# A change to a kernel

A Trainium2 kernel in raw Bass. Each change is traced through the code before it is run; then its result is given, and at the end why.

## The inputs

The reference program's inputs, by name, type and shape:

~~~text
x: float32 [8192, 128]
adj: float32 [8192, 8192]
L0_gnn_W: float32 [128, 128]
L0_gnn_B: float32 [128]
L0_ffn_gate_w: float32 [128, 16]
L0_ffn_gate_b: float32 [16]
L0_ffn_w1: float32 [16, 128, 256]
L0_ffn_b1: float32 [16, 256]
L0_ffn_w2: float32 [16, 256, 128]
L0_ffn_b2: float32 [16, 128]
L0_ffn_gamma: float32 [128]
L0_ffn_beta: float32 [128]
~~~

## The kernel

This version passes the check below. Parts that the changes do not touch are left out, as marked.

~~~python
import math
import concourse.bass as bass
from concourse import mybir
from contextlib import ExitStack
F32 = mybir.dt.float32
I32 = mybir.dt.int32
U32 = mybir.dt.uint32
ALU = mybir.AluOpType
ACT = mybir.ActivationFunctionType
AX = mybir.AxisListType
P = 128
EPS = 1e-5
TINY = 1e-18
PEAK = math.exp(-2.0)
def gnn_moe_kernel(nc, x, adj, gnn_w, gnn_b, gate_w, gate_b, w1, b1, w2, b2, gamma, beta, out):
    N, D = x.shape
    E, _, F = w1.shape
    FT = F // P
    K = 2
    TB = 4
    ROWS = TB * P
    GROUPS = N // ROWS
    JC = 512
    CHUNKS = N // JC
    RING = 8
    PAIRS = JC // (2 * P)
    PPG = CHUNKS * PAIRS
    STEPS = GROUPS * PPG
    WSLOTS = 3
    TSLOTS = 3
    X_PARTS = RING // 2
    BEHIND = 2
    PARTS_OF = GROUPS // X_PARTS
    SQUARE_LEAD, LOG_LEAD, MASK_LEAD = 2, 3, 4
    assert PAIRS == 2 and CHUNKS % RING == 0 and RING % 2 == 0
    BATCHES = (8, 6, 2)
    TILES = (2, 2, 1)
    UR = [t * P for t in TILES]
    UW = max(UR)
    FIRST = [sum(BATCHES[:b]) for b in range(len(BATCHES) + 1)]
    assert FIRST[-1] == GROUPS
    REGION = [n * ROWS + u for n, u in zip(BATCHES, UR)]
    BASE = [sum(E * r + u for r, u in zip(REGION[:b], UR)) for b in range(len(BATCHES) + 1)]
    UNITS = [K * n * ROWS // u + E for n, u in zip(BATCHES, UR)]
    UNIT0 = [sum(UNITS[:b]) for b in range(len(BATCHES) + 1)]
    NU = UNIT0[-1]
    MOST = max(UNITS)
    KB = K * TB
    W1, W2, B2, B1 = 0, F, F + FT * D, F + FT * D + D
    BLOB = B1 + FT
    adj_v = adj.rearrange("(g b p) j -> p g b j", b=TB, p=P)
    out_v = out.rearrange("(g b p) d -> p g b d", b=TB, p=P)
    x_v = x.rearrange("(t p) d -> p t d", p=P)
    rows_in = nc.dram_tensor("rows_in", [BASE[-1], D], F32).ap()
    rows_out = [nc.dram_tensor(f"rows_out{b}", [n * UR[b], D], F32).ap() for b, n in enumerate(UNITS)]
    y_kept = nc.dram_tensor("y_kept", [GROUPS, P, TB * D], F32).ap()
    ctx = ExitStack()
    with ctx:
        def sb(name, shape, dt=F32):
            return ctx.enter_context(nc.sbuf_tensor(name, shape, dt))
        def sem(name):
            return ctx.enter_context(nc.semaphore(name))
        chunk = sb("chunk", [P, RING, TB, JC])
        wT = sb("wT", [P, WSLOTS, 2 * ROWS])
        msg = sb("msg", [P, N // P, D])
        xs = sb("xs", [P, N // P, D])
        blobs = sb("blobs", [P, E, BLOB])
# ... lines 68 to 72 left out
        beta_bc = sb("beta_bc", [P, D])
        ident = sb("ident", [P, P])
        ones = sb("ones", [P, P])
        before = sb("before", [P, P])
        eps = sb("eps", [P, 1])
        zeros = sb("zeros", [P, UW // P * D])
        pool_carrier = sb("pool_carrier", [1, 3])
        iota_e = sb("iota_e", [P, E])
# ... lines 81 to 84 left out
        y = sb("y", [P, TB, D])
        yT = sb("yT", [P, ROWS])
        accT = yT
        stats = sb("stats", [P, TB, 6])
# ... lines 89 to 97 left out
        idxf = sb("idxf", [P, TB, K])
        dv = sb("dv", [P, TB])
        ed = sb("ed", [P, TB])
        share = sb("share", [P, N // P, K])
        hot = sb("hot", [P, K, TB, E])
        both = sb("both", [P, TB, E])
        rank = sb("rank", [P, TB, E])
        picked = sb("picked", [P, K, TB, E])
        rowf = sb("rowf", [P, K, TB])
        row_now = sb("row_now", [P, K, TB], I32)
        row_all = sb("row_all", [P, GROUPS, KB])
        row_back = sb("row_back", [P, GROUPS, KB], I32)
        nexts = sb("nexts", [P, E])
        ends = sb("ends", [1, len(BATCHES), E], I32)
        count = sb("count", [P, E])
        units_of = sb("units_of", [P, E])
        units_to = sb("units_to", [P, E])
        moves = sb("moves", [P, E])
        move = sb("move", [P, max(BATCHES) * KB])
        unit_e = sb("unit_e", [1, MOST])
        unit_s = sb("unit_s", [1, MOST])
        work = sb("work", [P, max(MOST * E, max(BATCHES) * KB * (E - 1))])
        e_tab = sb("e_tab", [1, NU], I32)
        r_tab = sb("r_tab", [1, NU], I32)
        SLOTS, RIN, RT, HT, RO, BACK, ZS, FIN = 4, 8, 3, 3, 4, 4, 3, 2
        ring = chunk[:, :, :, :].rearrange("p r b j -> p (r b j)")
        def carve(start, n, width):
            return [ring[:, start + i * width:start + (i + 1) * width] for i in range(n)]
        slots = carve(0, SLOTS, BLOB)
        RIN_AT = SLOTS * BLOB
        RT_AT = RIN_AT + RIN * UW
        HT_AT = RT_AT + RT * UW
        RO_AT = HT_AT + HT * FT * UW
        HALF = RING // 2 * TB * JC
        rin = carve(RIN_AT, RIN, UW)
        rT = carve(RT_AT, RT, UW)
        hT = carve(HT_AT, HT, FT * UW)
        ro = carve(RO_AT, RO, UW)
        assert RO_AT + RO * UW <= HALF
        back = [t.rearrange("p (k d) -> p k d", k=KB) for t in carve(HALF, BACK, KB * D)]
        zs = [t.rearrange("p (b d) -> p b d", b=TB) for t in carve(HALF + BACK * KB * D, ZS, ROWS)]
        fin = [t.rearrange("p (b d) -> p b d", b=TB) for t in carve(HALF + BACK * KB * D + ZS * ROWS, FIN, ROWS)]
        tp = [ctx.enter_context(nc.psum_tensor(f"tp{i}", [P, 2 * ROWS], F32)) for i in range(TSLOTS)]
        acc = ctx.enter_context(nc.psum_tensor("acc", [P, ROWS], F32))
        misc = ctx.enter_context(nc.psum_tensor("misc", [P, ROWS], F32))
        T_BANK, H_BANK, O_BANK = [tp[(STEPS - i) % TSLOTS] for i in (3, 2, 1)]
        t_bank = [T_BANK[:, i * ROWS:i * ROWS + UW] for i in range(2)]
        h_bank = [H_BANK[:, i * ROWS:i * ROWS + FT * UW] for i in range(2)]
        o_bank = [O_BANK[:, i * ROWS:i * ROWS + UW] for i in range(2)]
        loaded = [sem(f"chunk_loaded{i}") for i in range(RING)]
        gate_in = sem("gate_in")
        weights_in = sem("weights_in")
        x_in = sem("x_in")
        x_part = [sem(f"x_part{i}") for i in range(X_PARTS)]
        mean_full = sem("mean_full")
        centred = sem("centred")
        scaled = sem("scaled")
        masked = sem("masked")
        logged = sem("logged")
        inverted = sem("inverted")
        squared = sem("squared")
        turned = sem("turned")
        weighted = sem("weighted")
        added = sem("added")
        accT_out = sem("accT_out")
        blank = sem("blank")
        zeros_ok = sem("zeros_ok")
        const_ok = sem("const_ok")
        vec = sem("vector_step")
        mv_ready = sem("mv_ready")
        lnv_ready = sem("lnv_ready")
        guessed = sem("guessed")
        rs_ready = sem("rs_ready")
# ... lines 171 to 185 left out
        idx_ready = sem("idx_ready")
        rin_full = [sem(f"rin_full{i}") for i in range(RIN)]
        rin_turned = sem("rin_turned")
        rT_ready = sem("rT_ready")
        slot_full = sem("slot_full")
        hid_full = sem("hid_full")
        hT_ready = sem("hT_ready")
        o_full = sem("o_full")
        ro_ready = sem("ro_ready")
        ro_out = [sem(f"ro_out{i}") for i in range(RO)]
        back_in = [sem(f"back_in{i}") for i in range(BACK)]
        back_free = sem("back_free")
        z_in = [sem(f"z_in{i}") for i in range(ZS)]
        fin_ready = sem("fin_ready")
        stored = [sem(f"stored{i}") for i in range(FIN)]
        block = ctx.enter_context(nc.Block())
        AT_ONCE = 16
        GATE_DMAS, EXPERT_DMAS = 4, 4 + FT
        POOL_CONSTS = 7 + len(BATCHES)
        CONSTS = POOL_CONSTS + 1
        MISC = 4
        SETUP_MISC = 2
        def batch_at(i):
            return max(b for b in range(len(BATCHES)) if UNIT0[b] <= i)
        GATE_PACE = 1
        TABLE_AT, PADS_AT = 28, 47
        TAIL_TABLES = len(BATCHES) - 1
        COMBINE_WAIT, COMBINE_PACE, COMBINE_LONG = 8, 6, 10
        starts = []
        for b, n in enumerate(BATCHES):
            for _ in range(n):
                at = UNIT0[b + 1] + COMBINE_WAIT
                pace = COMBINE_PACE if starts and UR[batch_at(starts[-1])] > P else COMBINE_LONG
                starts.append(max(at, starts[-1] + pace) if starts else at)
        LAST = starts[-1] + COMBINE_LONG + 2
        def batch_of(u):
            return max(b for b in range(len(BATCHES)) if UNIT0[b] <= u)
        def row(t):
            return t.rearrange("(a d) -> a d", a=1).partition_broadcast(P)
        def rows(t, g):
            return t[:, g * TB:(g + 1) * TB, :] if len(t.shape) == 3 else t[:, g * TB:(g + 1) * TB]
        @block.sync
        def _(sp):
            def load(g, c):
                sp.dma_start(chunk[:, c % RING, :, :],
                             adj_v[:, g, :, c * JC:(c + 1) * JC]).then_inc(loaded[c % RING], 16)
# ... lines 232 to 239 left out
            expert_parts = ((blobs[:, :, W1:W1 + F], w1.rearrange("e h f -> h e f")),
                            (blobs[:, :, W2:W2 + D], w2[:, 0:P, :].rearrange("e f h -> f e h")),
                            (blobs[:, :, W2 + D:W2 + 2 * D], w2[:, P:2 * P, :].rearrange("e f h -> f e h")),
                            *[(blobs[:, :, B1 + t:B1 + t + 1], b1[:, t * P:(t + 1) * P].rearrange("e p -> p e").unsqueeze(2))
                              for t in range(FT)],
                            (blobs[:, :, B2:B2 + D],
                             b2.rearrange("(a e) d -> a e d", a=1).partition_broadcast(P).rearrange("p a e d -> p (a e) d")))
            def load_gate_weights():
                for dst, src in ((gws[:, :], gate_w), (gb_bc[:, :], row(gate_b)),
                                 (gamma_bc[:, :], row(gamma)), (beta_bc[:, :], row(beta))):
                    sp.dma_start(dst, src).then_inc(gate_in, 16)
            def load_expert_part(i):
                dst, src = expert_parts[i]
                with nc.allow_non_contiguous_dma(reason="the columns of the hidden bias, once"):
                    sp.dma_start(dst, src).then_inc(weights_in, 16)
            def store_y(g):
                sp.wait_ge(ln_ready, g + 1)
                sp.dma_start(y_kept[g, :, :], y[:, :, :].rearrange("p b d -> p (b d)")).then_inc(y_stored, 16)
            region_ends, unit_rows = {}, {}
            def pad(b, e):
                if e == 0:
                    sp.wait_ge(ends_ready, b + 1)
                    sp.wait_ge(zeros_ok, 2)
                    _, values = nc.values_load_multi_w_load_instructions(
                        ends[0:1, b, :], engines=[mybir.EngineType.SP], min_val=0, max_val=BASE[-1] - UW,
                        skip_runtime_bounds_check_because="a region's start plus the rows counted in it")
                    region_ends.update(zip(range(E), values))
                sp.dma_start(rows_in[bass.ds(region_ends[e], UR[b]), :].rearrange("(p t) d -> p (t d)", t=TILES[b]),
                             zeros[:, 0:UR[b]]).then_inc(padded, 16)
            for g in range(GROUPS):
                for c in range(CHUNKS):
                    if g == GROUPS - 1 and c + RING >= CHUNKS:
                        break
                    sp.wait_ge(turned, (g * CHUNKS + c + 1) * PAIRS)
                    n = c + RING
                    load(g + n // CHUNKS, n % CHUNKS)
                    if g == 0 and c == CHUNKS // 2:
                        load_gate_weights()
                    if g == 1 and c % 2 == 0 and c // 2 < EXPERT_DMAS:
# ... lines 279 to 285 left out
            def load_rows(u):
# ... lines 287 to 298 left out
                if u >= RIN:
                    sp.wait_ge(rin_turned, u - RIN + 1)
                sp.dma_start(rin[u % RIN][:, 0:UR[b]],
                             rows_in[bass.ds(unit_rows[u], UR[b]), :].rearrange("(p t) d -> p (t d)", t=TILES[b])
                             ).then_inc(rin_full[u % RIN], 16)
            def store_rows(u):
                b = batch_of(u)
                sp.wait_ge(ro_ready, u + 1)
                at = (u - UNIT0[b]) * UR[b]
                sp.dma_start(rows_out[b][at:at + UR[b], :].rearrange("(p t) d -> p (t d)", t=TILES[b]),
                             ro[u % RO][:, 0:UR[b]]).then_inc(ro_out[u % RO], 16)
            def load_z(g):
                if g == 0:
                    sp.wait_ge(y_stored, (GROUPS - 1) * 16)
                if g == GROUPS - 1:
                    sp.wait_ge(y_stored, GROUPS * 16)
                if g >= ZS:
                    sp.wait_ge(fin_ready, g - ZS + 1)
                sp.dma_start(zs[g % ZS].rearrange("p b d -> p (b d)"), y_kept[g, :, :]).then_inc(z_in[g % ZS], 16)
            def store_out(g):
                sp.wait_ge(fin_ready, g + 1)
                sp.dma_start(out_v[:, g, :, :], fin[g % FIN]).then_inc(stored[g % FIN], 16)
            sp.wait_ge(turned, (GROUPS - 1) * PPG + PPG - RING // 2 * PAIRS)
            for u in range(RIN):
                load_rows(u)
            sp.wait_ge(turned, STEPS)
            for i in range(LAST + 2):
                if 1 <= i <= NU:
                    store_rows(i - 1)
                if i + RIN < NU:
                    load_rows(i + RIN)
                if i == 9 * GATE_PACE:
                    store_y(GROUPS - 1)
                if 0 <= i - PADS_AT < E:
                    pad(len(BATCHES) - 1, i - PADS_AT)
                for g in range(GROUPS):
                    if i == starts[g] - COMBINE_PACE:
                        load_z(g)
                    if i == starts[g] + COMBINE_LONG + 1:
                        store_out(g)
            for i in range(FIN):
                sp.wait_ge(stored[i], GROUPS // FIN * 16)
        @block.gpsimd
        def _(pool):
            pool.memset(ident[:, :], 0.0).then_inc(blank, 1)
            pool.memset(before[:, :], 1.0).then_inc(blank, 1)
            pool.memset(ones[:, :], 1.0).then_inc(const_ok, 1)
            pool.memset(eps[:, :], EPS).then_inc(const_ok, 1)
            pool.wait_ge(blank, 2)
            pool.affine_select(out=ident[:, :], in_=ident[:, :], compare_op=ALU.not_equal, fill=1.0,
                               base=0, pattern=[[-1, P]], channel_multiplier=1).then_inc(const_ok, 1)
            pool.affine_select(out=before[:, :], in_=before[:, :], compare_op=ALU.is_gt, fill=0.0,
# ... lines 351 to 366 left out
            def carry():
                pool.tensor_tensor(pool_carrier[0:1, 0:1], pool_carrier[0:1, 1:2], pool_carrier[0:1, 2:3],
                                   ALU.mult).then_inc(carried, 1)
            for g in range(GROUPS):
# ... lines 371 to 374 left out
                for k in range(K):
                    for b in range(TB):
                        pool.indirect_dma_start(
                            rows_in, bass.IndirectOffsetOnAxis(row_now[:, k, b:b + 1].bitcast(U32), 0),
                            y[:, b, :], None).then_inc(scattered, 16)
            def results_there(b):
                for i in range(RO):
                    pool.wait_ge(ro_out[i], UNIT0[b + 1] // RO * 16)
            for b, n in enumerate(BATCHES):
                for g in range(FIRST[b], FIRST[b + 1]):
                    pool.wait_ge(carried, GROUPS + g)
                    if g == FIRST[b]:
                        results_there(b)
                        pool.wait_ge(idx_ready, b + 1)
                    if g >= BACK:
                        pool.wait_ge(back_free, g - BACK + 1)
                    carry()
                    for kb in range(KB):
                        pool.indirect_dma_start(
                            back[g % BACK][:, kb, :], None, rows_out[b],
                            bass.IndirectOffsetOnAxis(row_back[:, g, kb:kb + 1].bitcast(U32), 0)).then_inc(back_in[g % BACK], 16)
        @block.scalar
        def _(act):
            act.preload_act_table_set("natural_log_exp_and_others")
            act.sem_inc(weighted, WSLOTS)
            act.wait_ge(const_ok, CONSTS)
            def slot(c):
                return chunk[:, c % RING, :, :]
            def log(g, c):
                act.wait_ge(masked, g * CHUNKS + c + 1)
                act.activation(slot(c), slot(c), ACT.Ln, bias=TINY).then_inc(logged, 1)
            def invert(g, c):
                act.wait_ge(logged, g * CHUNKS + c + 1)
                act.activation(slot(c), slot(c), ACT.Exp, scale=-1.0).then_inc(inverted, 1)
            def weigh(g, m):
                act.wait_ge(turned, g * PPG + m + 1)
                act.wait_ge(added, g * PPG + m + 1)
                act.activation(wT[:, (g * PPG + m) % WSLOTS, :], tp[(g * PPG + m) % TSLOTS][:, :], ACT.Exp, scale=-2.0).then_inc(weighted, 1)
            def guess(j, i):
                act.wait_ge(mv_ready, j + 1)
                act.activation(lnv[:, i, :], mv_now[:, i, :, 1], ACT.Ln, bias=eps[:, 0:1]).then_inc(lnv_ready, 1)
                act.wait_ge(lnv_ready, j + 1)
                act.activation(rs[:, i, :], lnv[:, i, :], ACT.Exp, scale=-0.5).then_inc(guessed, 1)
            def gate_slot(g, m):
                if m == 4:
                    guess(GROUPS + g, 0)
                if m == 16:
                    act.wait_ge(diff_ready, g + 1)
                    act.activation(ed[:, :], dv[:, :], ACT.Exp).then_inc(exp_ready, 1)
            def keep_turned(j):
                act.wait_ge(misc_full, j * SETUP_MISC + 1)
                act.activation(yT[:, :], misc[:, :], ACT.Copy).then_inc(misc_read, 1)
            log(0, 0)
            guess(0, 0)
# ... lines 429 to 431 left out
            log(0, 1)
            invert(0, 1)
            keep_turned(1)
            log(0, 2)
            guess(2, 0)
            invert(0, 2)
            for g in range(GROUPS):
                for m in range(PPG):
                    c, k = divmod(m, PAIRS)
                    weigh(g, m)
                    if g == 0 and k == 1 and c + 2 < GROUPS:
                        keep_turned(c + 2)
                    n = c + LOG_LEAD
                    if not (g == GROUPS - 1 and n >= CHUNKS):
                        (log if k == 0 else invert)(g + n // CHUNKS, n % CHUNKS)
                    if g:
                        gate_slot(g - 1, m - BEHIND)
                    elif k == 0 and c + 3 < GROUPS:
                        guess(c + 3, (c + 3) % 2)
            def copy_rows(u):
                act.wait_ge(rin_turned, u + 1)
                if u >= RT:
                    act.wait_ge(hid_full, u - RT + 1)
                n = UR[batch_of(u)]
                act.activation(rT[u % RT][:, 0:n], t_bank[u % 2][:, 0:n], ACT.Copy).then_inc(rT_ready, 1)
            def relu_hidden(u):
                act.wait_ge(hid_full, u + 1)
                if u >= HT:
                    act.wait_ge(o_full, u - HT + 1)
                n = UR[batch_of(u)]
                for t in range(FT):
                    ins = act.activation(hT[u % HT][:, t * n:(t + 1) * n], h_bank[u % 2][:, t * n:(t + 1) * n],
                                         ACT.Relu, bias=slots[u % SLOTS][:, B1 + t:B1 + t + 1])
                ins.then_inc(hT_ready, 1)
            def combine_slot(g, m):
                i = g % 2
                if m == 4:
                    guess(2 * GROUPS + g, i)
                if m == 7:
                    act.wait_ge(rs_ready, g + 1)
                    for b in range(TB):
                        ins = act.activation(zs[g % ZS][:, b, :], zs[g % ZS][:, b, :], ACT.Identity,
                                             bias=shift[:, i, b:b + 1], scale=rs[:, i, b:b + 1])
                    ins.then_inc(zn_ready, 1)
            copy_rows(0)
            copy_rows(1)
            relu_hidden(0)
            for i in range(LAST):
                if i + 2 < NU:
                    copy_rows(i + 2)
                if i + 1 < NU:
                    relu_hidden(i + 1)
                if i % GATE_PACE == 0:
                    gate_slot(GROUPS - 1, i // GATE_PACE)
                for g in range(GROUPS):
                    combine_slot(g, i - starts[g])
        @block.vector
        def _(dve):
            steps = [0]
            def done(ins):
                steps[0] += 1
                ins.then_inc(vec, 1)
            def need():
                dve.wait_ge(vec, steps[0])
            def link(ins):
                done(ins)
                need()
            def slot(c):
                return chunk[:, c % RING, :, :]
            def mask(g, c):
                dve.wait_ge(loaded[c % RING], (g * (CHUNKS // RING) + c // RING + 1) * 16)
                dve.scalar_tensor_tensor(out=slot(c), in0=slot(c), scalar=1.0, in1=slot(c),
                                         op0=ALU.is_lt, op1=ALU.mult).then_inc(masked, 1)
            def square(g, c):
                dve.wait_ge(inverted, g * CHUNKS + c + 1)
                dve.scalar_tensor_tensor(out=slot(c), in0=slot(c), scalar=2.0, in1=slot(c),
                                         op0=ALU.subtract, op1=ALU.mult).then_inc(squared, 1)
            def row_stats(src):
                for b in range(TB):
                    ins = dve.bn_stats(stats[:, b, :], src[:, b, :])
                done(ins)
            def row_moments(i):
                need()
                for b in range(TB):
                    ins = dve.bn_aggr(mv_now[:, i, b, :], stats[:, b, :])
                ins.then_inc(mv_ready, 1)
            def refine(j, i, to):
                dve.wait_ge(guessed, j + 1)
                need()
                link(dve.scalar_tensor_tensor(out=nt[:, :], in0=mv_now[:, i, :, 1], scalar=EPS, in1=rs[:, i, :],
                                              op0=ALU.add, op1=ALU.mult))
                link(dve.tensor_tensor(nt[:, :], nt[:, :], rs[:, i, :], ALU.mult))
                link(dve.tensor_scalar(nt[:, :], nt[:, :], -0.5, 1.5, ALU.mult, ALU.add))
                done(dve.tensor_tensor(to, rs[:, i, :], nt[:, :], ALU.mult))
            dve.sem_inc(misc_read, 1)
            dve.wait_ge(x_in, 2 * 16)
            dve.tensor_scalar(wgs[:, :], wgs[:, :], PEAK, None, ALU.mult).then_inc(scaled, 1)
            dve.tensor_scalar(bg_bc[:, :], bg_bc[:, :], PEAK, None, ALU.mult).then_inc(scaled, 1)
            dve.memset(stats[:, :, :], 0.0).then_inc(const_ok, 1)
            dve.wait_ge(const_ok, CONSTS)
# ... lines 532 to 535 left out
            def norm_stats(j):
                dve.wait_ge(x_part[j // PARTS_OF], 16)
                if j:
                    dve.wait_ge(mv_ready, j)
                row_stats(rows(xs, j))
                row_moments(j % 2)
            def norm_rows(j):
                refine(j, j % 2, rows(rstd, j))
            def keep_messages(j):
                dve.wait_ge(misc_full, j * SETUP_MISC + 2)
                need()
                for b in range(TB):
                    ins = dve.scalar_tensor_tensor(out=rows(msg, j)[:, b, :], in0=misc[:, b * D:(b + 1) * D],
                                                   scalar=rows(rstd, j)[:, b:b + 1], in1=bg_bc[:, :],
                                                   op0=ALU.mult, op1=ALU.add)
                ins.then_inc(misc_read, 1)
            def message_slot(m):
                c, k = divmod(m, PAIRS)
                if k == 0 and c + 3 < GROUPS:
                    norm_stats(c + 3)
                if k == 1 and c + 2 < GROUPS:
                    norm_rows(c + 2)
                    keep_messages(c + 2)
# ... lines 559 to 571 left out
            def gate_sum(g):
                dve.wait_ge(added, (g + 1) * PPG + WSLOTS)
                dve.tensor_copy(accT[:, :], acc[:, :]).then_inc(accT_out, 1)
            def gate_slot(g, m):
                results = SETUP_MISC * GROUPS + g * MISC
# ... lines 577 to 643 left out
                if m == 23:
                    dve.wait_ge(exp_ready, g + 1)
                    done(dve.tensor_scalar(dv[:, :], ed[:, :], 1.0, None, ALU.add))
                if m == 24:
                    need()
# ... lines 649 to 655 left out
            def table_slot(b, m):
                n, most = BATCHES[b], BATCHES[b] * ROWS // UR[b]
                first = region0[:, b, :]
                if m == 0:
# ... lines 660 to 700 left out
                if m == 9:
                    need()
                    dve.tensor_scalar(e_tab[:, now], u_e, float(E - 1), None, ALU.min).then_inc(table_ready, 1)
                    done(dve.tensor_tensor(u_s, unit_no[:, 0:UNITS[b]], u_s, ALU.subtract))
                if m == 10:
# ... lines 706 to 710 left out
                if m == 12:
                    need()
                    dve.tensor_scalar(r_tab[:, now], u_s, float(BASE[b + 1] - UR[b]), None, ALU.min).then_inc(table_ready, 1)
                    done(dve.tensor_scalar(moves[:, :], units_of[:, :], float(UR[b]), -float(REGION[b]), ALU.mult, ALU.add))
                wide = [P, n * KB, E - 1]
# ... lines 716 to 732 left out
            for g in range(GROUPS):
# ... lines 734 to 738 left out
                for m in range(PPG):
                    if g and m == BEHIND:
                        gate_sum(g - 1)
                    c, k = divmod(m, PAIRS)
                    n = c + (MASK_LEAD if k == 0 else SQUARE_LEAD)
                    if not (g == GROUPS - 1 and n >= CHUNKS):
                        (mask if k == 0 else square)(g + n // CHUNKS, n % CHUNKS)
                    if g == 0:
                        message_slot(m)
                    else:
                        gate_slot(g - 1, m - BEHIND)
                    for b in range(TAIL_TABLES):
                        if g == FIRST[b + 1] + 1:
                            table_slot(b, m)
            experts = {}
            def fetch(u):
                b = batch_of(u)
                if u == 0:
                    dve.wait_ge(weights_in, EXPERT_DMAS * 16)
                if u == UNIT0[b]:
                    dve.wait_ge(table_ready, 2 * b + 2)
                if u == UNIT0[b] or u % AT_ONCE == 0:
                    upper = min(u // AT_ONCE * AT_ONCE + AT_ONCE, UNIT0[b + 1])
                    _, values = nc.values_load_multi_w_load_instructions(
                        e_tab[0:1, u:upper], engines=[mybir.EngineType.DVE], min_val=0, max_val=E - 1,
                        skip_runtime_bounds_check_because="a count of experts, clamped to the last one")
                    experts.update(zip(range(u, upper), values))
                if u >= SLOTS:
                    dve.wait_ge(ro_ready, u - SLOTS + 1)
                dve.tensor_copy(slots[u % SLOTS], blobs[:, bass.ds(experts[u], 1), :].rearrange("p a f -> p (a f)")).then_inc(slot_full, 1)
            def add_bias(u):
                dve.wait_ge(o_full, u + 1)
                if u >= RO:
                    dve.wait_ge(ro_out[u % RO], u // RO * 16)
                n, t = UR[batch_of(u)], TILES[batch_of(u)]
                dve.tensor_tensor(ro[u % RO][:, 0:n].rearrange("p (t d) -> p t d", t=t),
                                  o_bank[u % 2][:, 0:n].rearrange("p (t d) -> p t d", t=t),
                                  slots[u % SLOTS][:, B2:B2 + D].unsqueeze(1).to_broadcast([P, t, D]),
                                  ALU.add).then_inc(ro_ready, 1)
            def combine_slot(g, m):
                i, z = g % 2, zs[g % ZS]
                if m == 0:
                    dve.wait_ge(z_in[g % ZS], (g // ZS + 1) * 16)
                    dve.wait_ge(back_in[g % BACK], (g // BACK + 1) * KB * 16)
                if m in (0, 1):
                    if m == 1:
                        need()
                    for b in range(TB):
                        ins = dve.scalar_tensor_tensor(out=z[:, b, :], in0=back[g % BACK][:, m * TB + b, :],
                                                       scalar=rows(share, g)[:, b, m:m + 1], in1=z[:, b, :],
                                                       op0=ALU.mult, op1=ALU.add)
                    done(ins)
                if m == 2:
                    need()
                    dve.sem_inc(back_free, 1)
                    row_stats(z)
                if m == 3:
                    row_moments(i)
                if m == 5:
                    refine(2 * GROUPS + g, i, rs[:, i, :])
                if m == 6:
                    need()
                    dve.scalar_tensor_tensor(out=shift[:, i, :], in0=mv_now[:, i, :, 0], scalar=-1.0, in1=rs[:, i, :],
                                             op0=ALU.mult, op1=ALU.mult).then_inc(rs_ready, 1)
                if m == 8:
                    dve.wait_ge(zn_ready, g + 1)
                    done(dve.tensor_tensor(z, z, gamma_bc[:, :].unsqueeze(1).to_broadcast([P, TB, D]), ALU.mult))
                if m == 9:
                    need()
                    if g >= FIN:
                        dve.wait_ge(stored[g % FIN], g // FIN * 16)
                    dve.tensor_tensor(fin[g % FIN], z, rows(xs, g), ALU.add).then_inc(fin_ready, 1)
            dve.wait_ge(turned, (GROUPS - 1) * PPG + PPG - RING // 2 * PAIRS)
            for u in range(2):
                fetch(u)
            gate_sum(GROUPS - 1)
            for i in range(LAST):
                if 1 <= i <= NU:
                    add_bias(i - 1)
                if i + 2 < NU:
                    fetch(i + 2)
                if i % GATE_PACE == 0:
                    gate_slot(GROUPS - 1, i // GATE_PACE)
                table_slot(len(BATCHES) - 1, i - TABLE_AT)
                for g in range(GROUPS):
                    combine_slot(g, i - starts[g])
        @block.tensor
        def _(pe):
            pe.sem_inc(added, WSLOTS)
            pe.wait_ge(const_ok, CONSTS)
            pe.wait_ge(scaled, 1)
            pe.matmul(misc[:, 0:D], ones[:, :], wgs[:, :], start=True, stop=True).then_inc(mean_full, 1)
            def turn_rows(src):
                for b in range(TB):
                    ins = pe.transpose(misc[:, b * P:(b + 1) * P], src[:, b, :], ident[:, :])
                ins.then_inc(misc_full, 1)
            def message_turn(j):
                pe.wait_ge(misc_read, 1 + j * SETUP_MISC)
                pe.wait_ge(x_part[j // PARTS_OF], 16)
                turn_rows(rows(xs, j))
            def message_products(j):
                pe.wait_ge(misc_read, 1 + j * SETUP_MISC + 1)
                for b in range(TB):
                    ins = pe.matmul(misc[:, b * D:(b + 1) * D], yT[:, b * P:(b + 1) * P], wgs[:, :],
                                    start=True, stop=True)
                ins.then_inc(misc_full, 1)
# ... lines 845 to 848 left out
            def gate_slot(g, m):
                results = 1 + SETUP_MISC * GROUPS + g * MISC
                if m == 1:
                    pe.wait_ge(accT_out, g + 1)
                    pe.wait_ge(misc_read, results)
                    for b in range(TB):
                        ins = pe.transpose(misc[:, b * P:(b + 1) * P], accT[:, b * P:(b + 1) * P], ident[:, :])
                    ins.then_inc(misc_full, 1)
                if m == 7:
                    pe.wait_ge(ln_ready, g + 1)
                    turn_rows(y)
                if m == 10:
                    pe.wait_ge(misc_read, results + 2)
                    for b in range(TB):
                        ins = pe.matmul(misc[:, b * E:(b + 1) * E], yT[:, b * P:(b + 1) * P], gws[:, :],
                                        start=True, stop=True)
                    ins.then_inc(misc_full, 1)
                if m == 17:
                    pe.wait_ge(hot_ready, g + 1)
                    flat = both[:, :, :].rearrange("p b e -> p (b e)")
                    pe.matmul(misc[:, 0:TB * E], before[:, :], flat, start=True, stop=False, skip_group_check=True)
                    for d in range(1, TB):
                        pe.matmul(misc[:, d * E:TB * E], ones[:, :], flat[:, 0:(TB - d) * E], start=False,
                                  stop=(d == TB - 1), skip_group_check=True)
                    for b in range(TB):
                        ins = pe.matmul(misc[:, TB * E:(TB + 1) * E], ones[:, :], flat[:, b * E:(b + 1) * E],
                                        start=(b == 0), stop=(b == TB - 1), skip_group_check=True)
                    ins.then_inc(misc_full, 1)
            def products(g, m):
                pe.wait_ge(weighted, WSLOTS + g * PPG + m + 1)
                if g and m == 0:
                    pe.wait_ge(accT_out, g)
                if g == 0 and m % PAIRS == 0:
                    pe.wait_ge(misc_read, 1 + (m // PAIRS + 1) * SETUP_MISC)
                for k in range(2):
                    n = 2 * m + k
                    ins = pe.matmul(acc[:, :], msg[:, n, :], wT[:, (g * PPG + m) % WSLOTS, k * ROWS:(k + 1) * ROWS],
                                    start=(n == 0), stop=(n == 2 * PPG - 1))
                ins.then_inc(added, 1)
            for g in range(GROUPS):
                if g == 1:
                    pe.wait_ge(gate_in, GATE_DMAS * 16)
                for m in range(PPG):
                    c, k = divmod(m, PAIRS)
                    s = g * PPG + m
                    if k == 0:
                        pe.wait_ge(squared, g * CHUNKS + c + 1)
                    if s >= TSLOTS:
                        pe.wait_ge(weighted, WSLOTS + s + 1 - TSLOTS)
                    for t in range(2):
                        for b in range(TB):
                            j = (2 * k + t) * P
                            ins = pe.transpose(tp[s % TSLOTS][:, t * ROWS + b * P:t * ROWS + (b + 1) * P],
                                               chunk[:, c % RING, b, j:j + P], ident[:, :])
                    ins.then_inc(turned, 1)
                    if s >= BEHIND:
                        products(*divmod(s - BEHIND, PPG))
                    if g == 0 and c + 2 < GROUPS:
                        (message_turn if k == 0 else message_products)(c + 2)
                    if g:
                        gate_slot(g - 1, m - BEHIND)
            for m in range(PPG - BEHIND, PPG):
                products(GROUPS - 1, m)
            def turn_tile(u):
                pe.wait_ge(rin_full[u % RIN], (u // RIN + 1) * 16)
                if u >= 2:
                    pe.wait_ge(rT_ready, u - 1)
                for t in range(TILES[batch_of(u)]):
                    ins = pe.transpose(t_bank[u % 2][:, t * P:(t + 1) * P], rin[u % RIN][:, t * D:(t + 1) * D], ident[:, :])
                ins.then_inc(rin_turned, 1)
            def hidden(u):
                pe.wait_ge(slot_full, u + 1)
                pe.wait_ge(rT_ready, u + 1)
                if u >= 2:
                    pe.wait_ge(hT_ready, u - 1)
                n = UR[batch_of(u)]
                for t in range(FT):
                    ins = pe.matmul(h_bank[u % 2][:, t * n:(t + 1) * n],
                                    slots[u % SLOTS][:, W1 + t * P:W1 + (t + 1) * P], rT[u % RT][:, 0:n],
                                    start=True, stop=True)
                ins.then_inc(hid_full, 1)
            def output(u):
                pe.wait_ge(hT_ready, u + 1)
                if u >= 2:
                    pe.wait_ge(ro_ready, u - 1)
                n = UR[batch_of(u)]
                for r in range(0, n, P):
                    for t in range(FT):
                        ins = pe.matmul(o_bank[u % 2][:, r:r + D], hT[u % HT][:, t * n + r:t * n + r + P],
                                        slots[u % SLOTS][:, W2 + t * D:W2 + (t + 1) * D],
                                        start=(t == 0), stop=(t == FT - 1))
                ins.then_inc(o_full, 1)
            turn_tile(0)
            turn_tile(1)
            hidden(0)
            for i in range(NU):
                if i + 2 < NU:
                    turn_tile(i + 2)
                if i + 1 < NU:
                    hidden(i + 1)
                output(i)
                if i % GATE_PACE == 0:
                    gate_slot(GROUPS - 1, i // GATE_PACE)
_INS = ['x', 'adj', 'L0_gnn_W', 'L0_gnn_B', 'L0_ffn_gate_w', 'L0_ffn_gate_b', 'L0_ffn_w1', 'L0_ffn_b1',
        'L0_ffn_w2', 'L0_ffn_b2', 'L0_ffn_gamma', 'L0_ffn_beta']
_OUTS = [((8192, 128), 'float32')]
def kernel(**inputs):
    import numpy as _np
    import concourse.bacc as _bacc
    from concourse import mybir as _mybir
    from concourse.bass_utils import run_bass_kernel_spmd as _run
    nc = _bacc.Bacc("TRN2", target_bir_lowering=False, num_devices=1)
    arrays, args = {}, []
    for name in _INS:
        a = _np.ascontiguousarray(inputs[name])
        arrays[f"in_{name}_dram"] = a
        args.append(nc.dram_tensor(f"in_{name}_dram", a.shape, _mybir.dt.from_np(a.dtype), kind="ExternalInput").ap())
    for i, (shape, dtype) in enumerate(_OUTS):
        dt = _mybir.dt.from_np(_np.dtype(dtype))
        args.append(nc.dram_tensor(f"out_{i}_dram", shape, dt, kind="ExternalOutput").ap())
    gnn_moe_kernel(nc, *args)
    r = _run(nc, [arrays], core_ids=[0])
    got = tuple(r.results[0][f"out_{i}_dram"] for i in range(len(_OUTS)))
    return got[0]
~~~

## The check

Each version is built for the chip and then run in the instruction-level simulator with its race detector on. The run must end, and the outputs must be finite and agree with the reference within bounds. A version can fail by a data race, a semaphore race, a deadlock, NaN or inf, wrong values, a read of memory that it has not written, or a refusal by the build. The simulator fills memory that was never written with NaN and refuses most reads of bytes that still belong to an earlier tile. The race detector takes semaphore waits and drains, with what follows from them, as order. Queue order serves between TensorE's matmuls and transposes, except in the row-tile case below; on another engine it does not order a compute instruction's write after an earlier compute instruction's read, whatever the distance. It also counts as data races, when nothing orders them, two engines on one PSUM bank and 32-partition quadrant, reads included; two matmuls from different row tiles of one tiling mode into one bank and quadrant; and two Pool instructions in which different Q7 cores both read or both write the same 16 partitions, the cores being counted from each operand's start partition. A wait on an engine's compute instruction covers its earlier compute instructions. Most reads of SBUF or PSUM bytes last written under another tensor's name are refused, padding included.

## Change 1, to the kernel above

~~~diff
--- before.py
+++ after.py
@@ -119,31 +119,32 @@
         work = sb("work", [P, max(MOST * E, max(BATCHES) * KB * (E - 1))])
         e_tab = sb("e_tab", [1, NU], I32)
         r_tab = sb("r_tab", [1, NU], I32)
-        SLOTS, RIN, RT, HT, RO, BACK, ZS, FIN = 4, 8, 3, 3, 4, 4, 3, 2
+        SLOTS, RIN, RT, HT, RO, BACK, ZS, FIN = 6, 8, 4, 4, 4, 4, 3, 2
+        T_BANKS, H_BANKS, O_BANKS = 2, 3, 2
+        TURN_LEAD, HIDDEN_LEAD, FETCH_LEAD = 4, 2, 4
         ring = chunk[:, :, :, :].rearrange("p r b j -> p (r b j)")
-        def carve(start, n, width):
-            return [ring[:, start + i * width:start + (i + 1) * width] for i in range(n)]
+        spent = msg[:, :, :].rearrange("p n d -> p (n d)")
+        def carve(start, n, width, of=None):
+            of = ring if of is None else of
+            return [of[:, start + i * width:start + (i + 1) * width] for i in range(n)]
         slots = carve(0, SLOTS, BLOB)
         RIN_AT = SLOTS * BLOB
-        RT_AT = RIN_AT + RIN * UW
-        HT_AT = RT_AT + RT * UW
-        RO_AT = HT_AT + HT * FT * UW
+        RO_AT = RIN_AT + RIN * UW
         HALF = RING // 2 * TB * JC
         rin = carve(RIN_AT, RIN, UW)
-        rT = carve(RT_AT, RT, UW)
-        hT = carve(HT_AT, HT, FT * UW)
+        rT = carve(0, RT, UW, spent)
+        hT = carve(RT * UW, HT, FT * UW, spent)
         ro = carve(RO_AT, RO, UW)
-        assert RO_AT + RO * UW <= HALF
+        assert RO_AT + RO * UW <= HALF and (RT + HT * FT) * UW <= N // P * D
         back = [t.rearrange("p (k d) -> p k d", k=KB) for t in carve(HALF, BACK, KB * D)]
         zs = [t.rearrange("p (b d) -> p b d", b=TB) for t in carve(HALF + BACK * KB * D, ZS, ROWS)]
         fin = [t.rearrange("p (b d) -> p b d", b=TB) for t in carve(HALF + BACK * KB * D + ZS * ROWS, FIN, ROWS)]
         tp = [ctx.enter_context(nc.psum_tensor(f"tp{i}", [P, 2 * ROWS], F32)) for i in range(TSLOTS)]
         acc = ctx.enter_context(nc.psum_tensor("acc", [P, ROWS], F32))
         misc = ctx.enter_context(nc.psum_tensor("misc", [P, ROWS], F32))
-        T_BANK, H_BANK, O_BANK = [tp[(STEPS - i) % TSLOTS] for i in (3, 2, 1)]
-        t_bank = [T_BANK[:, i * ROWS:i * ROWS + UW] for i in range(2)]
-        h_bank = [H_BANK[:, i * ROWS:i * ROWS + FT * UW] for i in range(2)]
-        o_bank = [O_BANK[:, i * ROWS:i * ROWS + UW] for i in range(2)]
+        t_bank = [tp[0][:, i * ROWS:i * ROWS + UW] for i in range(T_BANKS)]
+        h_bank = [tp[1][:, 0:FT * UW], tp[1][:, ROWS:ROWS + FT * UW], tp[2][:, 0:FT * UW]]
+        o_bank = [tp[2][:, ROWS:ROWS + UW], acc[:, 0:UW]]
         loaded = [sem(f"chunk_loaded{i}") for i in range(RING)]
         gate_in = sem("gate_in")
         weights_in = sem("weights_in")
@@ -453,14 +454,14 @@
                 if u >= RT:
                     act.wait_ge(hid_full, u - RT + 1)
                 n = UR[batch_of(u)]
-                act.activation(rT[u % RT][:, 0:n], t_bank[u % 2][:, 0:n], ACT.Copy).then_inc(rT_ready, 1)
+                act.activation(rT[u % RT][:, 0:n], t_bank[u % T_BANKS][:, 0:n], ACT.Copy).then_inc(rT_ready, 1)
             def relu_hidden(u):
                 act.wait_ge(hid_full, u + 1)
                 if u >= HT:
                     act.wait_ge(o_full, u - HT + 1)
                 n = UR[batch_of(u)]
                 for t in range(FT):
-                    ins = act.activation(hT[u % HT][:, t * n:(t + 1) * n], h_bank[u % 2][:, t * n:(t + 1) * n],
+                    ins = act.activation(hT[u % HT][:, t * n:(t + 1) * n], h_bank[u % H_BANKS][:, t * n:(t + 1) * n],
                                          ACT.Relu, bias=slots[u % SLOTS][:, B1 + t:B1 + t + 1])
                 ins.then_inc(hT_ready, 1)
             def combine_slot(g, m):
@@ -473,14 +474,15 @@
                         ins = act.activation(zs[g % ZS][:, b, :], zs[g % ZS][:, b, :], ACT.Identity,
                                              bias=shift[:, i, b:b + 1], scale=rs[:, i, b:b + 1])
                     ins.then_inc(zn_ready, 1)
-            copy_rows(0)
-            copy_rows(1)
-            relu_hidden(0)
+            for u in range(TURN_LEAD):
+                copy_rows(u)
+            for u in range(HIDDEN_LEAD):
+                relu_hidden(u)
             for i in range(LAST):
-                if i + 2 < NU:
-                    copy_rows(i + 2)
-                if i + 1 < NU:
-                    relu_hidden(i + 1)
+                if i + TURN_LEAD < NU:
+                    copy_rows(i + TURN_LEAD)
+                if i + HIDDEN_LEAD < NU:
+                    relu_hidden(i + HIDDEN_LEAD)
                 if i % GATE_PACE == 0:
                     gate_slot(GROUPS - 1, i // GATE_PACE)
                 for g in range(GROUPS):
@@ -772,7 +774,7 @@
                     dve.wait_ge(ro_out[u % RO], u // RO * 16)
                 n, t = UR[batch_of(u)], TILES[batch_of(u)]
                 dve.tensor_tensor(ro[u % RO][:, 0:n].rearrange("p (t d) -> p t d", t=t),
-                                  o_bank[u % 2][:, 0:n].rearrange("p (t d) -> p t d", t=t),
+                                  o_bank[u % O_BANKS][:, 0:n].rearrange("p (t d) -> p t d", t=t),
                                   slots[u % SLOTS][:, B2:B2 + D].unsqueeze(1).to_broadcast([P, t, D]),
                                   ALU.add).then_inc(ro_ready, 1)
             def combine_slot(g, m):
@@ -809,14 +811,14 @@
                         dve.wait_ge(stored[g % FIN], g // FIN * 16)
                     dve.tensor_tensor(fin[g % FIN], z, rows(xs, g), ALU.add).then_inc(fin_ready, 1)
             dve.wait_ge(turned, (GROUPS - 1) * PPG + PPG - RING // 2 * PAIRS)
-            for u in range(2):
+            for u in range(FETCH_LEAD):
                 fetch(u)
             gate_sum(GROUPS - 1)
             for i in range(LAST):
                 if 1 <= i <= NU:
                     add_bias(i - 1)
-                if i + 2 < NU:
-                    fetch(i + 2)
+                if i + FETCH_LEAD < NU:
+                    fetch(i + FETCH_LEAD)
                 if i % GATE_PACE == 0:
                     gate_slot(GROUPS - 1, i // GATE_PACE)
                 table_slot(len(BATCHES) - 1, i - TABLE_AT)
@@ -911,41 +913,44 @@
                 products(GROUPS - 1, m)
             def turn_tile(u):
                 pe.wait_ge(rin_full[u % RIN], (u // RIN + 1) * 16)
-                if u >= 2:
-                    pe.wait_ge(rT_ready, u - 1)
+                if u >= T_BANKS:
+                    pe.wait_ge(rT_ready, u - T_BANKS + 1)
                 for t in range(TILES[batch_of(u)]):
-                    ins = pe.transpose(t_bank[u % 2][:, t * P:(t + 1) * P], rin[u % RIN][:, t * D:(t + 1) * D], ident[:, :])
+                    ins = pe.transpose(t_bank[u % T_BANKS][:, t * P:(t + 1) * P], rin[u % RIN][:, t * D:(t + 1) * D], ident[:, :])
                 ins.then_inc(rin_turned, 1)
             def hidden(u):
                 pe.wait_ge(slot_full, u + 1)
                 pe.wait_ge(rT_ready, u + 1)
-                if u >= 2:
-                    pe.wait_ge(hT_ready, u - 1)
+                if u >= H_BANKS:
+                    pe.wait_ge(hT_ready, u - H_BANKS + 1)
                 n = UR[batch_of(u)]
                 for t in range(FT):
-                    ins = pe.matmul(h_bank[u % 2][:, t * n:(t + 1) * n],
+                    ins = pe.matmul(h_bank[u % H_BANKS][:, t * n:(t + 1) * n],
                                     slots[u % SLOTS][:, W1 + t * P:W1 + (t + 1) * P], rT[u % RT][:, 0:n],
                                     start=True, stop=True)
                 ins.then_inc(hid_full, 1)
             def output(u):
                 pe.wait_ge(hT_ready, u + 1)
-                if u >= 2:
-                    pe.wait_ge(ro_ready, u - 1)
+                if u >= O_BANKS:
+                    pe.wait_ge(ro_ready, u - O_BANKS + 1)
+                elif u == 1:
+                    pe.wait_ge(accT_out, GROUPS)
                 n = UR[batch_of(u)]
                 for r in range(0, n, P):
                     for t in range(FT):
-                        ins = pe.matmul(o_bank[u % 2][:, r:r + D], hT[u % HT][:, t * n + r:t * n + r + P],
+                        ins = pe.matmul(o_bank[u % O_BANKS][:, r:r + D], hT[u % HT][:, t * n + r:t * n + r + P],
                                         slots[u % SLOTS][:, W2 + t * D:W2 + (t + 1) * D],
                                         start=(t == 0), stop=(t == FT - 1))
                 ins.then_inc(o_full, 1)
-            turn_tile(0)
-            turn_tile(1)
-            hidden(0)
+            for u in range(TURN_LEAD):
+                turn_tile(u)
+            for u in range(HIDDEN_LEAD):
+                hidden(u)
             for i in range(NU):
-                if i + 2 < NU:
-                    turn_tile(i + 2)
-                if i + 1 < NU:
-                    hidden(i + 1)
+                if i + TURN_LEAD < NU:
+                    turn_tile(i + TURN_LEAD)
+                if i + HIDDEN_LEAD < NU:
+                    hidden(i + HIDDEN_LEAD)
                 output(i)
                 if i % GATE_PACE == 0:
                     gate_slot(GROUPS - 1, i // GATE_PACE)
~~~

### Trace

**Step 1. The hunks in order.**
- Sizes and carving: SLOTS 4→6, RT and HT 3→4, with new bank counts and leads. `rT` and `hT` move from `chunk` to `msg`; `rin` and `ro` shift inside `chunk`.
- PSUM: `t_bank` is on `tp[0]`, `h_bank` on `tp[1]` plus the first bank of `tp[2]`, `o_bank` on the second bank of `tp[2]` plus `acc`.
- ACT: `copy_rows` and `relu_hidden` index by the new counts; leads are 4 and 2.
- DVE: `add_bias` indexes by O_BANKS; `fetch` leads by 4, with four fetches before `gate_sum(GROUPS - 1)`.
- PE: new waits on `rT_ready`, `hT_ready`, `ro_ready`, a new wait on `accT_out`, and leads of 4 and 2.

**Step 2. Space in `chunk`.** D=128 and N=8192 give GROUPS=16, CHUNKS=16, PPG=32, STEPS=512. `rows_out` and the single-column-block bias layout fit FT=2, F=256 (w2 is split into 0:P and P:2P). BLOB = 256+256+128+2 = 642. Slots take 0..3851, `rin` 3852..5899, `ro` 5900..6923, and HALF is 8192, so the assert holds. Who may still be reading the first half? DVE and SP both wait for `turned` ≥ 15·32+32−8 = 504, which covers chunks 8..11 of the last group, in ring slots 0..3. Slots 4 and 5 lie at 2568..3851, inside ring slot 1. That wait covers them.

**Step 3. `rT` and `hT` in `msg`.** `msg` has 64·128 = 8192 columns and 4·256+4·512 = 3072 are used, which are blocks n = 0..23. `products(15, m)` reads them on PE. Can ACT write before those reads end? `copy_rows(0)` waits `rin_turned` ≥ 1, raised by `turn_tile(0)`, which PE issues after `products(15, 31)`. The Trainium skill (TensorE) says matmuls start and complete in program order, and the check lets a wait cover earlier instructions of that engine. The DVE writes in `keep_messages` reach PE through `misc_read`: `products(0, 30)` waits for 1+16·2, so they too precede ACT. `hT` is written later, after `hid_full`. Views of one tensor keep the name `msg`, so no foreign-name read arises.

**Step 4. PSUM takeover.** Steps 509, 510, 511 used `tp[2]`, `tp[0]`, `tp[1]`. Does `turn_tile(0)` overwrite `tp[0]` while `weigh` of step 510 reads it? The last product waits `weighted` ≥ 3+480+31+1 = 515, that is, step 511's `weigh`. All six banks are therefore read out before any tail write, `h_bank[2]` and `o_bank[0]` included. All eight banks are used once: six `tp`, `acc`, `misc`. The widths, 512 columns for `h_bank` and 256 for the others, each stay inside one 2 KiB bank.

**Step 5. `acc` as `o_bank[1]`.** `gate_sum(15)` reads `acc` on DVE and increments `accT_out` to 16. `output(1)` takes the `elif u == 1` arm and waits `accT_out` ≥ GROUPS = 16. `output(3)` waits `ro_ready` ≥ 2, so `add_bias(1)` has read. `add_bias(1)` waits `o_full` ≥ 2. `output(0)` does not touch `acc`. The new start=True groups in `acc` follow the closed group of `products`, and the row-halves r=0 and r=128 run one after another, so clearing the bank's bits loses no open sum.

**Step 6. Bank rotation.** `turn_tile(u)` waits `rT_ready` ≥ u−1, so `copy_rows(u-2)` is over; the period is 2. `hidden(u)` waits `hT_ready` ≥ u−2, so `relu_hidden(u-3)` is over; the period is 3. At u=3, hidden waits for 1 and reuses `h_bank[0]`. `output(u)` waits `ro_ready` ≥ u−1, period 2. At u=95: `turn_tile` needs 94, `hidden` needs 93, `output` needs 94. `h_bank[2]` and `o_bank[0]` share the tensor `tp[2]` but sit in different banks, so ACT on one and DVE on the other do not collide.

**Step 7. Operand buffers.** `copy_rows(4)` waits `hid_full` ≥ 1, so `hidden(0)` has read `rT[0]`. `relu_hidden(4)` waits `o_full` ≥ 1, so `output(0)` has read `hT[0]`. `fetch(6)` waits `ro_ready` ≥ 1: `add_bias(0)` followed `o_full` 1, which followed `hT_ready` 1, so PE, ACT and DVE have all left `slots[0]`. `fetch(u)` is in DVE trip u−4, and `add_bias(u-6)` in trip u−5, earlier on the queue, so this wait cannot block itself. Read after write: `hidden(u)` waits `slot_full` ≥ u+1, and ACT's bias and DVE's bias reads follow through `hid_full` and `o_full`. The `rin` handshake is unchanged at depth 8.

**Step 8. Deadlock in the prologue?** PE `turn_tile(2)` needs `copy_rows(0)`, and `turn_tile(3)` needs `copy_rows(1)`; ACT runs those first. `hidden(0)` and `hidden(1)` need fetches 0 and 1. ACT's `relu_hidden(0)` and `(1)` then pass. DVE's four fetches need no free slot, and `gate_sum` waits `added` ≥ 515, met by PE before its tail. `output(1)` on PE thus waits on something that needs only earlier PE work.

**Step 9. Steady trips.** At trip i, PE needs `copy_rows(i+2)` (ACT trip i−2), fetch i+2 (DVE trip i−2), `relu_hidden(i-1)` for hidden, `relu_hidden(i)` for output, and `add_bias(i-2)` (DVE trip i−1). ACT trip i needs PE's `turn_tile(i+4)`, `hidden(i+2)` and `output(i-2)`; the first two come in PE's trip i before `output(i)`. DVE trip i needs `output(i-1)`. No arrow points to a later trip. `gate_slot` stays at the end of PE's trip i, and ACT reaches its own after PE work placed before that, so the known gate waits gain no reversed arrow. Parts of `gate_slot` are left out.

**Step 10. Batch boundaries.** With E=16, UNITS are 48, 40, 32 and UNIT0 is 0, 48, 88, 120. SP loads unit 88 in trip 80, after pads in trips 47..62. DVE's `fetch(88)` moves to trip 84, while `table_slot` m=12 ran in trip 40. PE's `turn_tile(72)`, inside the middle batch, moves to trip 68, still behind SP's trip 64, whose `store_rows(63)` needs only `output(63)`. The middle boundary has its tables made in the main loop. Combining starts at 56, and Pool's `results_there(0)` needs unit 47, which depends on no combine work. Parts of `load_rows` and `table_slot` are left out, and the printed trips leave room.

**Step 11. Semaphore races and register loads.** Each changed wait is on a semaphore raised by one compute engine in that phase. `ro_out` keeps its order: `add_bias(40)` waits `ro_out[0]` ≥ 160 before the store of unit 40. `fetch` still loads at most 16 expert values at once, at the same units.

**Step 12. Weighing.** No fault was found. The riskiest new accesses are `output(1)` into `acc`, closed by `pe.wait_ge(accT_out, GROUPS)`, and ACT's writes into `msg`, closed by `act.wait_ge(rin_turned, u + 1)`. The remaining doubt lies in left-out lines that might still use `acc` or `msg` late. The forecast is a pass.

Verdict before the run: it passes the check (chance of passing: 88 in 100).

### Result

The version passed the check. It also gave the right result on a Trainium2 chip.

## Why change 1 passed

A near version failed with a data race:

~~~text
PsumBankConflict: PSUM bank conflict (core 0): Activation READ(tp0) and the earlier PE WRITE(tp0) both use PSUM bank 0, partitions 0-31, and nothing orders them: the earlier instruction is PE instruction #5553 and engine Activation is only synchronized with PE instructions through #5551.
Prior Instruction I-18742 :  PE Matmult out=[dt.float32@tp0_set+384:[[1024, 128], [1, 128]]] in=[dt.float32@ident_set:[[128, 128], [1, 128]], dt.float32@chunk_set+4236:[[16384, 128], [1, 128]]] start_tensor_calc=True stop_tensor_calc=True is_transpose=True tile_size=(128, 128) tile_position=(0, 0)  update:S[rin_turned]++1
[cut]
~~~

From that version to this one:

~~~diff
--- before.py
+++ after.py
@@ -121,5 +121,5 @@
         r_tab = sb("r_tab", [1, NU], I32)
         SLOTS, RIN, RT, HT, RO, BACK, ZS, FIN = 6, 8, 4, 4, 4, 4, 3, 2
-        T_BANKS, H_BANKS, O_BANKS = 4, 3, 4
+        T_BANKS, H_BANKS, O_BANKS = 2, 3, 2
         TURN_LEAD, HIDDEN_LEAD, FETCH_LEAD = 4, 2, 4
         ring = chunk[:, :, :, :].rearrange("p r b j -> p (r b j)")
@@ -143,7 +143,7 @@
         acc = ctx.enter_context(nc.psum_tensor("acc", [P, ROWS], F32))
         misc = ctx.enter_context(nc.psum_tensor("misc", [P, ROWS], F32))
-        t_bank = [tp[0][:, i * UW:(i + 1) * UW] for i in range(T_BANKS)]
+        t_bank = [tp[0][:, i * ROWS:i * ROWS + UW] for i in range(T_BANKS)]
         h_bank = [tp[1][:, 0:FT * UW], tp[1][:, ROWS:ROWS + FT * UW], tp[2][:, 0:FT * UW]]
-        o_bank = [half[:, i * UW:(i + 1) * UW] for half in (tp[2][:, ROWS:2 * ROWS], acc[:, :]) for i in range(2)]
+        o_bank = [tp[2][:, ROWS:ROWS + UW], acc[:, 0:UW]]
         loaded = [sem(f"chunk_loaded{i}") for i in range(RING)]
         gate_in = sem("gate_in")
@@ -934,5 +934,5 @@
                 if u >= O_BANKS:
                     pe.wait_ge(ro_ready, u - O_BANKS + 1)
-                elif u == O_BANKS // 2:
+                elif u == 1:
                     pe.wait_ge(accT_out, GROUPS)
                 n = UR[batch_of(u)]
~~~

The easiest place to break was the placement of the per-unit PSUM buffers. The rule comes from the check and the Trainium skill's PSUM page: two engines conflict on one bank and quadrant even at disjoint columns.

The near version had `T_BANKS` at 4 and `t_bank` at `tp[0][:, i * UW:(i + 1) * UW]`. With UW = 256, buffers 0 and 1 shared a 512-column bank. Its message names a transpose into tp0+384 from chunk+4236. That is 256+128 and 3852+256+128: the second half of unit 1. The Activation read is cut off, but is likely `copy_rows(0)`. It waits `rin_turned` ≥ 1, which covers `turn_tile(0)` only, matching "only synchronized with PE instructions through #5551". `turn_tile(1)` had no `rT_ready` wait, so it could write the bank being read.

Here `tp[0][:, i * ROWS:i * ROWS + UW]` starts buffer 1 at column 512, the next bank. `turn_tile(2)`, back in buffer 0, waits `pe.wait_ge(rT_ready, u - T_BANKS + 1)`, which is 1, so `copy_rows(0)` is over. `o_bank` likewise has one buffer per bank, `tp[2][:, ROWS:ROWS + UW]` and `acc[:, 0:UW]`, and each `h_bank` has its own.

No chip run of the near version is shown. The skill's PSUM page says such a pair raises `PSUM_COLLISION`.

The trace in hindsight. The forecast was right. Step 4 ("All eight banks are used once") with step 6's rotation counts decided it.

Step 8, "needs only earlier PE work", is false: `gate_sum` is queued behind `fetch(0)`, which also waits `weights_in` and `table_ready` ≥ 2. Step 10, "needs only output(63)", is false: `store_rows(63)` waits `ro_ready` ≥ 64, raised by `add_bias(63)` in DVE trip 64, behind combine slots that start at trip 56. Neither makes a cycle. Step 1 calls the PE waits on `rT_ready` and `ro_ready` new, but with `T_BANKS` and `O_BANKS` at 2 they are the old waits rewritten, with the same thresholds; of those three only the `hT_ready` wait changed.

Steps 9 and 10 rested partly on left-out lines of `gate_slot`, `load_rows` and `table_slot`. The passing check settles the doubt about late uses of `acc` or `msg` for that run.

To carry over. When a change adds or repacks rotating PSUM buffers, compute each buffer's bank from its column offset. Where two share a bank, check that a wait orders the writer of one against the reader of the other, since a wait sized for buffer reuse does not.
